# A change to a kernel

A Trainium2 kernel in Tile. Each change is traced through the code before it is run; then its result is given, and at the end why.

## The inputs

From the reference program:

~~~python
kernel_name = 'mk_recurrent_d1_jaxref_r8_f6554f'
_drawn_inputs = setup_inputs
def setup_inputs(seed: int=0):
    np.random.seed(seed)
    _w = jnp.asarray
    def _L0_attn_setup():
        import jax, jax.numpy as jnp
        import numpy as np
        B, L, D = (2, 256, 256)
        H, G, E = (16, 4, 128)
        KV = H // G
        OUT = D
        key = jax.random.key(seed)
        ks = jax.random.split(key, 12)
        s_in = 1.0 / np.sqrt(D)
        s_o = 1.0 / np.sqrt(H * E)
        return {'x': jax.random.normal(ks[0], (B, L, D), jnp.float32), 'Wq': jax.random.normal(ks[1], (D, H * E), jnp.float32) * s_in, 'bq': jnp.zeros((H * E,), jnp.float32), 'Wk': jax.random.normal(ks[2], (D, KV * E), jnp.float32) * s_in, 'bk': jnp.zeros((KV * E,), jnp.float32), 'Wv': jax.random.normal(ks[3], (D, KV * E), jnp.float32) * s_in, 'bv': jnp.zeros((KV * E,), jnp.float32), 'Wo': jax.random.normal(ks[4], (H * E, OUT), jnp.float32) * s_o, 'bo': jnp.zeros((OUT,), jnp.float32), 'gamma': jnp.ones((OUT,), jnp.float32), 'beta': jnp.zeros((OUT,), jnp.float32)}
    _L0_attn_in = _L0_attn_setup()
    def _L0_ffn_setup():
        import jax, jax.numpy as jnp
        import numpy as np
        HIDDEN = 256
        INTER = 1024
        BATCH, LOCAL_SEQ = (2, 512)
        key = jax.random.key(seed)
        k1, k2, k3 = jax.random.split(key, 3)
        h_shard = jax.random.normal(k1, (BATCH, LOCAL_SEQ, HIDDEN), dtype=jnp.float32)
        w_gate_up = jax.random.normal(k2, (2 * INTER, HIDDEN), dtype=jnp.float32) * 0.02
        w_down = jax.random.normal(k3, (HIDDEN, INTER), dtype=jnp.float32) * 0.02
        return {'h_shard': h_shard, 'w_gate_up': w_gate_up, 'w_down': w_down}
    _L0_ffn_in = _L0_ffn_setup()
    _d = {'L0_attn_x': _L0_attn_in['x'], 'L0_attn_Wq': _L0_attn_in['Wq'], 'L0_attn_bq': _L0_attn_in['bq'], 'L0_attn_Wk': _L0_attn_in['Wk'], 'L0_attn_bk': _L0_attn_in['bk'], 'L0_attn_Wv': _L0_attn_in['Wv'], 'L0_attn_bv': _L0_attn_in['bv'], 'L0_attn_Wo': _L0_attn_in['Wo'], 'L0_attn_bo': _L0_attn_in['bo'], 'L0_attn_gamma': _L0_attn_in['gamma'], 'L0_attn_beta': _L0_attn_in['beta'], 'L0_ffn_w_gate_up': _L0_ffn_in['w_gate_up'], 'L0_ffn_w_down': _L0_ffn_in['w_down']}
    _x0 = _d['L0_attn_x']
    _d['L0_attn_x'] = jax.random.normal(jax.random.fold_in(jax.random.key(seed), 1), (4, 512, 256), dtype=_x0.dtype)
    del _x0
    return _d
def setup_inputs(seed=0):
    import zlib
    import numpy as np
    out = dict(_drawn_inputs(seed))
    spreads = {'L0_attn_bq': (0.0, 0.8),
     'L0_attn_bk': (0.0, 0.8),
     'L0_attn_bv': (0.0, 0.8),
     'L0_attn_bo': (0.0, 0.8),
     'L0_attn_gamma': (1.0, 0.6),
     'L0_attn_beta': (0.0, 0.8)}
    factors = {'L0_attn_Wq': 8.0,
     'L0_attn_Wk': 8.0,
     'L0_attn_Wv': 8.0,
     'L0_attn_Wo': 8.0,
     'L0_ffn_w_gate_up': 2.798}
    for name, (base, spread) in spreads.items():
        noise = np.random.default_rng([zlib.crc32(name.encode()), seed]).standard_normal(out[name].shape)
        drawn = base * np.exp(spread * noise) if base else spread * noise
        out[name] = jnp.asarray(drawn.astype(out[name].dtype))
    for name, factor in factors.items():
        out[name] = (out[name] * factor).astype(out[name].dtype)
    return out
~~~

## The kernel

This version passes the check below.

~~~python
import math
from contextlib import ExitStack, contextmanager, nullcontext
import concourse.bass as bass
import concourse.tile as tile
from concourse import mybir
from concourse.bass import ds, ts
from concourse.masks import make_identity
from concourse._compat import with_exitstack
F32 = mybir.dt.float32
F32R = mybir.dt.float32r
AF = mybir.ActivationFunctionType
ALU = mybir.AluOpType
PSUM = bass.MemoryType.PSUM
DRAM = bass.MemoryType.DRAM
P = 128
EPS = 1e-5
MASK = -1e9
HIGHEST = 3.4028235e38
TUNE = {}
@with_exitstack
def kernel_body(
    ctx: ExitStack,
    tc: tile.TileContext,
    x: bass.AP,
    wq: bass.AP,
    bqT: bass.AP,
    wk: bass.AP,
    bkT: bass.AP,
    wv: bass.AP,
    bvT: bass.AP,
    wo: bass.AP,
    bo: bass.AP,
    gamma: bass.AP,
    beta: bass.AP,
    wguT: bass.AP,
    wdT: bass.AP,
    out: bass.AP,
):
    nc = tc.nc
    B, L, D = x.shape
    E = bqT.shape[0]
    H = bqT.shape[1]
    KV = bkT.shape[1]
    G = H // KV
    INTER = wdT.shape[0]
    NT = L // P
    ND = D // P
    NI = INTER // P
    assert E == P and L == 512 and KV * E == 512 and G == 4 and ND == 2
    SCALE = 1.0 / math.sqrt(E)
    const = ctx.enter_context(tc.tile_pool(name="const", bufs=1))
    work = ctx.enter_context(tc.tile_pool(name="work", bufs=2))
    psum = ctx.enter_context(tc.tile_pool(name="psum", bufs=2, space=PSUM))
    dram = ctx.enter_context(tc.tile_pool(name="dram", bufs=1, space=DRAM))
    def pair(tag, bufs, name, n=512):
        return work.tile([P, 2, n], F32R, tag=tag, bufs=bufs, name=name)
    def split_psum(dst, src, bias=None):
        hi, lo = dst[:, 0], dst[:, 1]
        if bias is None:
            first = nc.scalar.copy(hi, src)
            nc.vector.tensor_tensor(lo, src, hi.bitcast(F32), ALU.subtract)
        else:
            first = nc.scalar.activation(hi, src, AF.Identity, bias=bias)
            nc.vector.scalar_tensor_tensor(lo, src, bias, hi.bitcast(F32), ALU.add, ALU.subtract)
        return first
    def product(out_ap, lhs, rhs, first, last, **kw):
        nc.tensor.matmul(out_ap, lhs[0], rhs[0], start=first, stop=False, **kw)
        nc.tensor.matmul(out_ap, lhs[0], rhs[1], start=False, stop=False, **kw)
        nc.tensor.matmul(out_ap, lhs[1], rhs[0], start=False, stop=last, **kw)
    def split_sbuf(dst, src, hi_on, lo_on):
        if hi_on is nc.scalar:
            nc.scalar.copy(dst[0], src)
        else:
            hi_on.tensor_scalar(dst[0], src, 1.0, 1.0, ALU.mult, ALU.mult)
        lo_on.tensor_tensor(dst[1], src, dst[0].bitcast(F32), ALU.subtract)
    def load_w(name, views, hi_on=None, lo_on=None):
        st = work.tile([P, 1024], F32, tag="stage", bufs=2, name=f"st_{name}")
        at = 0
        for v in views:
            n = math.prod(v.shape[1:])
            dst = st[:, ds(at, n)]
            if len(v.shape) == 3:
                dst = dst.rearrange("p (a n) -> p a n", a=v.shape[1])
            nc.sync.dma_start(dst, v)
            at += n
        w = work.tile([P, 2, 1024], F32R, tag="w", bufs=10, name=f"w_{name}")
        n = 512
        for k in range(1024 // n):
            split_sbuf(
                (w[:, 0, ts(k, n)], w[:, 1, ts(k, n)]), st[:, ts(k, n)], hi_on or nc.gpsimd, lo_on or nc.gpsimd
            )
        return w
    def load_x(b, tag):
        t = work.tile([P, NT, D], F32, tag=tag, bufs=2, name=f"x_{b}")
        src = x[b].rearrange("(t p) d -> p t d", p=P)
        if b == 0:
            for i in range(NT):
                (nc.sync, nc.scalar)[i % 2].dma_start(t[:, i], src[:, i])
        else:
            nc.sync.dma_start(t, src)
        return t
    gu_v = wguT.rearrange("(c p) (u f) -> c p u f", p=P, u=2)
    wd_v = wdT.rearrange("(f p) n -> p f n", p=P)
    wq_v = wq.rearrange("(c p) (r g e) -> c g p r e", p=P, r=G, g=KV)
    wo_v = wo.rearrange("(r g e) n -> g e r n", r=G, g=KV)
    def load_first():
        st = work.tile([P, ND, 2, 2, P], F32, tag="stage", bufs=2, name="st_gu0")
        w = work.tile([P, 2, 1024], F32R, tag="w", bufs=10, name="w_gu0")
        wv_ = w.rearrange("p s (c u f n) -> p s c u f n", c=ND, u=2, f=2)
        for f in range(2):
            for c in range(ND):
                (nc.sync, nc.scalar)[c].dma_start(st[:, c, :, f], gu_v[c][:, :, ts(f, P)])
        for f in range(2):
            split_sbuf((wv_[:, 0, :, :, f], wv_[:, 1, :, :, f]), st[:, :, :, f], nc.scalar, nc.gpsimd)
        return w
    xs = {0: load_x(0, "xT")}
    ident = const.tile([P, P], F32, name="ident")
    make_identity(nc, ident)
    mhalf = const.tile([P, NT], F32, name="mhalf")
    nc.gpsimd.memset(mhalf, -0.5)
    warm = const.tile([P, 1], F32, name="warm")
    nc.scalar.activation(warm, mhalf[:, 0:1], AF.Silu)
    mv = const.tile([P, B, NT, 2], F32, name="mv")
    rstd = const.tile([P, B, NT], F32, name="rstd")
    def moments(dst, src, name):
        st = work.tile([P, nc.vector.BN_STATS_DIM], F32, tag="st", bufs=4, name=name)
        nc.vector.bn_stats(st, src)
        nc.vector.bn_aggr(dst, st)
    def inverse_root(dst, var):
        nc.vector.tensor_scalar(dst, var, EPS, 1.0, ALU.add, ALU.mult)
        nc.gpsimd.tensor_tensor(dst, dst, mhalf[:, : dst.shape[1]], ALU.pow)
    def stats(b, t0, t1):
        for t in range(t0, t1):
            moments(mv[:, b, t], xs[b][:, t], f"st_{b}_{t}")
        inverse_root(rstd[:, b, t0:t1], mv[:, b, t0:t1, 1])
    xT_dram = [dram.tile([P, ND, 2, L], F32, tag=f"xT{b}", name=f"xT_dram_{b}") for b in range(B)]
    fin_dram = [dram.tile([P, NT, 3, D], F32, tag=f"fin{b}", name=f"fin_dram_{b}") for b in range(B)]
    def normed(b, t):
        xn = work.tile([P, D], F32, tag="xn", bufs=3, name=f"xn_{b}_{t}")
        nc.vector.tensor_scalar(
            xn, xs[b][:, t], mv[:, b, t, 0:1], rstd[:, b, t : t + 1], ALU.subtract, ALU.mult
        )
        nc.sync.dma_start(fin_dram[b][:, t, 0], xn)
        return xn
    xT = {}
    def transposed(b, t):
        if t == 0:
            xT[b] = [pair("pt", 4, f"xT_{b}_{c}") for c in range(ND)]
        xn = [normed(b, t), normed(b, t + 1)]
        pt = psum.tile([P, ND, 2, P], F32, tag="t", bufs=2, name=f"pxt_{b}_{t}")
        for c in range(ND):
            for k in range(2):
                nc.tensor.transpose(pt[:, c, k], xn[k][:, ts(c, P)], ident)
        for c in range(ND):
            dst = xT[b][c][:, :, ds(t * P, 2 * P)]
            split_psum(dst, pt[:, c].rearrange("p k q -> p (k q)"))
        if t + 2 == NT:
            for c in range(ND):
                nc.sync.dma_start(xT_dram[b][:, c], xT[b][c].bitcast(F32))
    def reload(b):
        xT[b] = [pair("xT", 2, f"xT_{b}_{c}_again") for c in range(ND)]
        for c in range(ND):
            nc.sync.dma_start(xT[b][c].bitcast(F32), xT_dram[b][:, c])
    def x_pair(b, c):
        return xT[b][c][:, 0], xT[b][c][:, 1]
    for t in range(0, NT, 2):
        stats(0, t, t + 2)
        transposed(0, t)
        if t == 0:
            wgu = [load_first()]
    mask = const.tile([P, L], F32, name="mask")
    nc.gpsimd.memset(mask, 0.0)
    nc.gpsimd.affine_select(
        out=mask[:, ds(L - P, P)],
        in_=mask[:, ds(L - P, P)],
        compare_op=ALU.is_ge,
        fill=MASK / SCALE,
        base=0,
        pattern=[[-1, P]],
        channel_multiplier=1,
    )
    for s in range(1, 4):
        wgu.append(
            load_w(
                f"gu{s}",
                [gu_v[c][:, :, ts(s, 256)] for c in range(ND)],
                nc.scalar,
                nc.gpsimd if s == 2 else nc.vector,
            )
        )
    for b in range(1, B):
        xs[b] = load_x(b, ("xT", "xT", "p", "p")[b])
    wd = [load_w(f"d{s}", [wd_v[:, ts(s, 4)]]) for s in range(2)]
    bq_sb = const.tile([P, H], F32, name="bq_sb")
    bk_sb = const.tile([P, KV], F32, name="bk_sb")
    bv_sb = const.tile([P, KV], F32, name="bv_sb")
    bo_sb = const.tile([P, D], F32, name="bo_sb")
    gamma_sb = const.tile([P, D], F32, name="gamma_sb")
    beta_sb = const.tile([P, D], F32, name="beta_sb")
    nc.sync.dma_start(gamma_sb, gamma.partition_broadcast(P))
    nc.sync.dma_start(beta_sb, beta.partition_broadcast(P))
    nc.sync.dma_start(bk_sb, bkT)
    nc.sync.dma_start(bq_sb, bqT)
    nc.sync.dma_start(bv_sb, bvT)
    nc.sync.dma_start(bo_sb, bo.partition_broadcast(P))
    ff_tags = [("s", 2), ("s", 2), ("t", 2), ("t", 2), ("mm", 1), ("c", 1)]
    h_tags = [("q", 6)] * 6 + [("k", 5)] * 2 + [("v", 5)] * 2
    h_last = [("q", 6)] * 2 + [("k", 5)] * 3 + [("v", 5)] * 3
    n_ff, n_h = 0, 0
    latest = {}
    inner = {}
    def gate_up(b, f):
        nonlocal n_ff, n_h
        ps = []
        w = wgu[f // 2]
        for u in range(2):
            tags = ff_tags if b + 1 < B else ff_tags[:4]
            tag, bufs = tags[n_ff % len(tags)]
            n_ff += 1
            ps.append(psum.tile([P, L], F32, tag=tag, bufs=bufs, name=f"pg_{b}_{f}_{u}"))
        parts = 2 if (b, f) == (0, 0) else 1
        n = L // parts
        for m in range(parts):
            for u in range(2):
                for c in range(ND):
                    at = c * 512 + u * 256 + (f % 2) * P
                    hi, lo = x_pair(b, c)
                    product(
                        ps[u][:, ts(m, n)],
                        (w[:, 0, ds(at, P)], w[:, 1, ds(at, P)]),
                        (hi[:, ts(m, n)], lo[:, ts(m, n)]),
                        m == 0 and c == 0,
                        c == ND - 1,
                        skip_group_check=parts > 1,
                    )
        h = work.tile([P, L], F32, tag="ctx", bufs=2, name=f"h_{b}_{f}")
        nc.scalar.activation(h, ps[0], AF.Silu)
        nc.vector.tensor_tensor(h, h, ps[1], ALU.mult)
        tag, bufs = h_tags[n_h % len(h_tags)] if b + 1 < B else h_last[f]
        n_h += 1
        hT = pair(tag, bufs, f"hT_{b}_{f}")
        nc.scalar.copy(hT[:, 0], h)
        nc.vector.tensor_tensor(hT[:, 1], h, hT[:, 0].bitcast(F32), ALU.subtract)
        inner[b, f] = hT
    def down(b, t):
        pd = psum.tile([P, D], F32, tag=f"y{t % 2}", bufs=1, name=f"pd_{b}_{t}")
        for f in range(NI):
            hT = inner[b, f][:, :, ts(t, P)]
            w = wd[f // 4][:, :, ts(f % 4, D)]
            product(pd, (hT[:, 0], hT[:, 1]), (w[:, 0], w[:, 1]), f == 0, f == NI - 1)
        g = work.tile([P, 3, D], F32, tag="gate", bufs=2, name=f"gate_{b}_{t}")
        latest.setdefault("gate", []).append(nc.scalar.activation(g[:, 0], pd, AF.Silu))
        eng = nc.gpsimd if b + 1 < B else nc.vector
        eng.tensor_tensor(g[:, 1], g[:, 0], gamma_sb, ALU.mult)
        eng.tensor_tensor(g[:, 2], g[:, 0], beta_sb, ALU.mult)
        eng.tensor_tensor(g[:, 2], g[:, 2], xs[b][:, t], ALU.add)
        nc.sync.dma_start(fin_dram[b][:, t, 1:], g[:, 1:])
    kT, vv, qT, probs, pT, ctxT = {}, {}, {}, {}, {}, {}
    wqs, wos = {}, {}
    q0, k0 = {}, {}
    banks = ["mm", "c"]
    def free_bank():
        banks.append(banks.pop(0))
        return banks[-1]
    @contextmanager
    def behind(*keys):
        with ExitStack() as stack:
            for k in keys:
                for ins in latest[k]:
                    stack.enter_context(tc.issue_after(ins.ins))
            yield
    def whole(t, tag, bufs, name):
        w = work.tile([P, P], F32, tag=tag, bufs=bufs, name=name)
        nc.gpsimd.tensor_tensor(w, t[:, 0, :P].bitcast(F32), t[:, 1, :P].bitcast(F32), ALU.add)
        return w
    def keys(b, g):
        pk = psum.tile([P, L], F32, tag=free_bank(), bufs=1, name=f"pk_{b}_{g}")
        for c in range(ND):
            at = c * 512 + g * E
            product(pk, (wk_sb[:, 0, ds(at, E)], wk_sb[:, 1, ds(at, E)]), x_pair(b, c), c == 0, c == ND - 1)
        k = pair("k", 5, f"kT_{b}_{g}")
        split_psum(k, pk, bk_sb[:, g : g + 1])
        kT[b, g] = k
        k0[b, g] = whole(k, "k0", 2, f"k0_{b}_{g}")
    def values(b, t):
        pv = psum.tile([P, KV * E], F32, tag=free_bank(), bufs=1, name=f"pv_{b}_{t}")
        for c in range(ND):
            xp = x_pair(b, c)
            product(
                pv,
                (xp[0][:, ts(t, P)], xp[1][:, ts(t, P)]),
                (wv_sb[:, 0, ts(c, 512)], wv_sb[:, 1, ts(c, 512)]),
                c == 0,
                c == ND - 1,
            )
        v = pair("v", 5, f"v_{b}_{t}")
        split_psum(v, pv)
        vv[b, t] = v
    def queries(b, g, r):
        h = r * KV + g
        pq = psum.tile([P, L], F32, tag=free_bank(), bufs=1, name=f"pq_{b}_{h}")
        w = wqs[g]
        for c in range(ND):
            at = c * 512 + r * E
            product(pq, (w[:, 0, ds(at, E)], w[:, 1, ds(at, E)]), x_pair(b, c), c == 0, c == ND - 1)
        q = pair("q", 6, f"qT_{b}_{h}")
        split_psum(q, pq, bq_sb[:, h : h + 1])
        qT[b, g, r] = q
        q0[b, g, r] = whole(q, "q0", 5, f"q0_{b}_{h}")
    pair_p = None
    def scores(b, g, i, r):
        nonlocal pair_p
        n = (i + 1) * P
        k = kT[b, g]
        if r == 0:
            if (b, g, i) == steps[-1]:
                p = pair_p[:, :, 2 * P :]
            elif (b, g, i) == steps[-2]:
                pair_p = work.tile([P, G, 3 * P], F32, tag="p", bufs=2, name="p_last")
                p = pair_p[:, :, : 2 * P]
            else:
                p = work.tile([P, G, n], F32, tag="p", bufs=2, name=f"p_{b}_{g}_{i}")
            least = work.tile([P, G], F32, tag="least", bufs=3, name=f"least_{b}_{g}_{i}")
            total = work.tile([P, G], F32, tag="total", bufs=3, name=f"total_{b}_{g}_{i}")
            probs[b, g, i] = p, least, total
        p, least, total = probs[b, g, i]
        q = qT[b, g, r]
        ps = psum.tile([P, L], F32, tag="s", bufs=2, name=f"ps_{b}_{g}_{i}_{r}")
        if i == 0:
            nc.tensor.matmul(ps[:, :P], q0[b, g, r], k0[b, g], start=True, stop=True)
        else:
            product(
                ps[:, :n],
                (q[:, 0, ts(i, P)], q[:, 1, ts(i, P)]),
                (k[:, 0, :n], k[:, 1, :n]),
                True,
                True,
            )
        pr = p[:, r]
        nc.vector.tensor_tensor_reduce(
            pr,
            ps[:, :n],
            mask[:, ds(L - n, n)],
            scale=-SCALE,
            scalar=HIGHEST,
            op0=ALU.add,
            op1=ALU.min,
            accum_out=least[:, r : r + 1],
        )
        with behind("gate") if (b, g, i) == (0, 0, 0) else nullcontext():
            exp = nc.scalar.activation(
                pr,
                pr,
                AF.Exp,
                bias=least[:, r : r + 1],
                scale=-1.0,
                accum_out=total[:, r : r + 1],
            )
        if r == 0:
            latest["exp"] = []
        latest["exp"].append(exp)
        if (b, g) == (B - 1, KV - 1):
            latest[f"exp{i}"] = latest["exp"]
        latest["dve"] = [nc.vector.reciprocal(total[:, r : r + 1], total[:, r : r + 1])]
        latest["pool"] = [nc.gpsimd.tensor_scalar(pr, pr, total[:, r : r + 1], 1.0, ALU.mult, ALU.mult)]
    def transposed_probs(b, g, i, j):
        p = probs[b, g, i][0]
        pt = psum.tile([P, G, P], F32, tag="t", bufs=2, name=f"pt_{b}_{g}_{i}_{j}")
        for r in range(G):
            nc.tensor.transpose(pt[:, r], p[:, r, ts(j, P)], ident)
        t = pair("pt", 4, f"pT_{b}_{g}_{i}_{j}")
        split_psum(t, pt.rearrange("p r q -> p (r q)"))
        pT[b, g, i, j] = t
    def weighted(b, g, i, j):
        if j == 0:
            tag = "mm" if (b, g, i) == steps[-1] else "c"
            ctxT[b, g, i] = psum.tile([P, G * P], F32, tag=tag, bufs=1, name=f"pc_{b}_{g}_{i}")
        pc = ctxT[b, g, i]
        t = pT.pop((b, g, i, j))
        v = vv[b, j][:, :, ts(g, E)]
        product(pc, (v[:, 0], v[:, 1]), (t[:, 0], t[:, 1]), j == 0, j == i)
        if j == i:
            c = pair("stage" if (b, g, i) == steps[-1] else "ctx", 2, f"ctxT_{b}_{g}_{i}")
            latest["ctx"] = [split_psum(c, pc, bv_sb[:, g : g + 1])]
            ctxT[b, g, i] = c
    acc, ys = {}, {}
    mv2 = const.tile([P, B, NT, 2], F32, name="mv2")
    def projected(b, g, i, r):
        if g == 0 and r == 0 and i % 2 == 0:
            acc[b, i // 2] = psum.tile([P, 2, D], F32, tag=f"y{i // 2}", bufs=1, name=f"py_{b}_{i // 2}")
        py = acc[b, i // 2][:, i % 2]
        c = ctxT[b, g, i]
        product(
            py,
            (c[:, 0, ts(r, P)], c[:, 1, ts(r, P)]),
            (wos[g][:, 0, ts(r, D)], wos[g][:, 1, ts(r, D)]),
            g == 0 and r == 0 and i % 2 == 0,
            g == KV - 1 and r == G - 1,
            skip_group_check=True,
        )
        if g == KV - 1 and r == G - 1:
            if b not in ys:
                ys[b] = work.tile([P, NT, D], F32, tag="stage", bufs=2, name=f"y_{b}")
            nc.vector.tensor_tensor(ys[b][:, i], py, bo_sb, ALU.add)
    def activated(b, tiles):
        t0, t1 = min(tiles), max(tiles) + 1
        nc.scalar.activation(ys[b][:, t0:t1], ys[b][:, t0:t1], AF.Gelu)
    fin = {}
    def load_fin(b, t):
        fin[b, t] = work.tile([P, 3, D], F32, tag="gate", bufs=2, name=f"fin_{b}_{t}")
        nc.sync.dma_start(fin[b, t], fin_dram[b][:, t])
    def finished(b, t, last):
        y = ys[b][:, t]
        f = fin.pop((b, t))
        (nc.vector if last else nc.gpsimd).tensor_tensor(y, y, f[:, 0], ALU.add)
        moments(mv2[:, b, t], y, f"st2_{b}_{t}")
        rs = work.tile([P, 1], F32, tag="rs2", name=f"rs2_{b}_{t}")
        inverse_root(rs, mv2[:, b, t, 1:2])
        nc.vector.scalar_tensor_tensor(y, y, mv2[:, b, t, 0:1], f[:, 1], ALU.subtract, ALU.mult)
        nc.vector.scalar_tensor_tensor(y, y, rs, f[:, 2], ALU.mult, ALU.add)
        nc.sync.dma_start(out[b].rearrange("(t p) d -> t p d", p=P)[t], y)
    for b in range(1, B):
        stats(b, 0, NT)
    wk_sb = load_w("k", [wk.rearrange("(c p) n -> p c n", p=P)])
    wv_sb = load_w("v", [wv.rearrange("(c p) n -> p c n", p=P)])
    def load_group(g, half=None):
        if half != 1:
            wqs[g] = load_w(f"q{g}", [wq_v[c, g] for c in range(ND)])
        if half != 0:
            wos[g] = load_w(f"o{g}", [wo_v[g]])
    load_group(0)
    steps = []
    for b in range(B):
        for g in range(KV):
            order = range(NT)
            if (b, g) == (B - 1, KV - 1):
                order = reversed(order)
            steps += [(b, g, i) for i in order]
    for b in range(B):
        for f in range(NI):
            gate_up(b, f)
            if b > 0 and f < NT:
                down(b - 1, f)
            if b + 1 < B:
                if f in (3, 5):
                    transposed(b + 1, f - 3)
                if b + 2 == B and f == NI - 1:
                    reload(0)
            elif f == 1:
                keys(0, 0)
            elif f < 2:
                pass
            elif f < 6:
                queries(0, 0, f - 2)
            elif f == 6:
                values(0, 0)
            else:
                keys(0, 1)
    for t in range(NT):
        down(B - 1, t)
    for r in range(G):
        scores(0, 0, 0, r)
        if r > 1:
            keys(0, r)
    values(0, 1)
    banks = ["mm"]
    load_group(1)
    def ahead(b, g, n):
        if g == 0 and n + 1 < NT and (b, n) != (0, 0):
            yield values, (b, n + 1)
        if g + 1 < KV:
            yield queries, (b, g + 1, n)
        elif b + 1 < B:
            if n == 0:
                reload(b + 1)
            yield keys, (b + 1, n)
            yield queries, (b + 1, 0, n)
            if n == NT - 1:
                yield values, (b + 1, 0)
    def load_group_behind(g, half):
        with behind("pool"):
            load_group(g, half)
    def finished_behind(b, t):
        with behind("pool", "dve"):
            finished(b, t, False)
    def activated_behind(b, tiles):
        with behind(TUNE.get("gelu_behind", "ctx")):
            activated(b, tiles)
    for s, (b, g, i) in enumerate(steps[:-2]):
        n = s % NT
        chunks = []
        for m, (f, a) in enumerate(ahead(b, g, n)):
            chunks.append((0.01 + 0.3 * m, f, a))
        for r in range(G):
            chunks.append((0.05 + 0.17 * r, scores, steps[s + 1] + (r,)))
            if s + 3 == len(steps):
                chunks.append((0.05 + 0.17 * r + 0.1, scores, steps[s + 2] + (r,)))
        for j in range(i + 1):
            chunks.append((0.2 + 0.4 * j / (i + 1), transposed_probs, (b, g, i, j)))
            chunks.append((0.45 + 0.5 * j / (i + 1), weighted, (b, g, i, j)))
        if s > 0:
            for r in range(G):
                chunks.append((0.1 + 0.12 * r, projected, steps[s - 1] + (r,)))
        if b > 0:
            if (g, n) == TUNE.get("gelu_at", (0, NT - 1)):
                chunks.append((TUNE.get("gelu_pos", 0.0), activated_behind, (b - 1, range(NT))))
                chunks.append((0.6, load_fin, (b - 1, 0)))
            elif g == TUNE.get("fin_g", 1):
                if n + 1 < NT:
                    chunks.append((0.6, load_fin, (b - 1, n + 1)))
                chunks.append((TUNE.get("fin_pos", 0.7), finished_behind, (b - 1, n)))
        if b == 0 and g + 2 < KV and n in (1, 2):
            chunks.append((0.9, load_group_behind, (g + 2, n - 1)))
        for _, f, a in sorted(chunks, key=lambda c: c[0]):
            f(*a)
    before, s1, s0 = steps[-3:]
    for j in range(s1[2] + 1):
        transposed_probs(*s1, j)
    for j in range(s0[2] + 1):
        transposed_probs(*s0, j)
    load_fin(B - 1, steps[-4][2])
    with behind("exp1", "exp0"):
        activated(B - 1, [steps[-4][2]])
    finished(B - 1, steps[-4][2], True)
    for r in range(G):
        projected(*before, r)
        if r == 1:
            for j in range(s1[2] + 1):
                weighted(*s1, j)
    for j in range(s0[2] + 1):
        weighted(*s0, j)
    load_fin(B - 1, before[2])
    activated(B - 1, [before[2]])
    for r in range(G):
        projected(*s1, r)
    finished(B - 1, before[2], True)
    for r in range(G):
        projected(*s0, r)
    for _, _, t in (s1, s0):
        load_fin(B - 1, t)
        activated(B - 1, [t])
        finished(B - 1, t, True)
def kernel(
    L0_attn_x,
    L0_attn_Wq,
    L0_attn_bq,
    L0_attn_Wk,
    L0_attn_bk,
    L0_attn_Wv,
    L0_attn_bv,
    L0_attn_Wo,
    L0_attn_bo,
    L0_attn_gamma,
    L0_attn_beta,
    L0_ffn_w_gate_up,
    L0_ffn_w_down,
):
    import numpy as _np
    import concourse.bacc as _bacc
    from concourse.bass_utils import run_bass_kernel_spmd as _run
    given = {
        "x": L0_attn_x,
        "wq": L0_attn_Wq,
        "bqT": _np.asarray(L0_attn_bq).reshape(-1, P).T,
        "wk": L0_attn_Wk,
        "bkT": _np.asarray(L0_attn_bk).reshape(-1, P).T,
        "wv": L0_attn_Wv,
        "bvT": _np.asarray(L0_attn_bv).reshape(-1, P).T,
        "wo": L0_attn_Wo,
        "bo": L0_attn_bo,
        "gamma": L0_attn_gamma,
        "beta": L0_attn_beta,
        "wguT": _np.asarray(L0_ffn_w_gate_up).T,
        "wdT": _np.asarray(L0_ffn_w_down).T,
    }
    nc = _bacc.Bacc("TRN2", target_bir_lowering=False, num_devices=1, dynamic_dma_scratch_size=1024)
    arrays, args = {}, []
    for name, a in given.items():
        a = _np.ascontiguousarray(a)
        arrays[f"in_{name}_dram"] = a
        args.append(
            nc.dram_tensor(f"in_{name}_dram", a.shape, mybir.dt.from_np(a.dtype), kind="ExternalInput").ap()
        )
    shape = arrays["in_x_dram"].shape
    args.append(nc.dram_tensor("out_0_dram", shape, F32, kind="ExternalOutput").ap())
    with tile.TileContext(nc, schedule_with_timeline_sim=True) as tc:
        kernel_body(tc, *args)
    r = _run(nc, [arrays], core_ids=[0])
    return r.results[0]["out_0_dram"]
~~~

## The check

Each version is built for the chip and then run in the instruction-level simulator with its race detector on. The run must end, and the outputs must be finite and agree with the reference within bounds. A version can fail by a data race, a semaphore race, a deadlock, NaN or inf, wrong values, a read of memory that it has not written, or a refusal by the build. The simulator fills memory that was never written with NaN and refuses most reads of bytes that still belong to an earlier tile. Tile gives a tile its slot at its first write; tiles of one tag take their slots in the order in which the code first writes them, while other ready work may be reordered; a deadlock over slots is found when the kernel is built. The race detector takes semaphore waits and drains, with what follows from them, as order. Queue order serves between TensorE's matmuls and transposes, except in the row-tile case below; on another engine it does not order a compute instruction's write after an earlier compute instruction's read, whatever the distance. It also counts as data races, when nothing orders them, two engines on one PSUM bank and 32-partition quadrant, reads included; two matmuls from different row tiles of one tiling mode into one bank and quadrant; and two Pool instructions in which different Q7 cores both read or both write the same 16 partitions, the cores being counted from each operand's start partition. A wait on an engine's compute instruction covers its earlier compute instructions. Most reads of SBUF or PSUM bytes last written under another tensor's name are refused, padding included.

## Change 1, to the kernel above

~~~diff
--- before.py
+++ after.py
@@ -14,6 +14,7 @@
 DRAM = bass.MemoryType.DRAM
 P = 128
 EPS = 1e-5
+S = 32
 MASK = -1e9
 HIGHEST = 3.4028235e38
 TUNE = {}
@@ -67,6 +68,10 @@
         nc.tensor.matmul(out_ap, lhs[0], rhs[0], start=first, stop=False, **kw)
         nc.tensor.matmul(out_ap, lhs[0], rhs[1], start=False, stop=False, **kw)
         nc.tensor.matmul(out_ap, lhs[1], rhs[0], start=False, stop=last, **kw)
+    mhalf = const.tile([P, NT], F32, name="mhalf")
+    nc.gpsimd.memset(mhalf, -0.5)
+    warm = const.tile([P, 1], F32, name="warm")
+    nc.scalar.activation(warm, mhalf[:, 0:1], AF.Silu)
     def split_sbuf(dst, src, hi_on, lo_on):
         if hi_on is nc.scalar:
             nc.scalar.copy(dst[0], src)
@@ -90,36 +95,38 @@
                 (w[:, 0, ts(k, n)], w[:, 1, ts(k, n)]), st[:, ts(k, n)], hi_on or nc.gpsimd, lo_on or nc.gpsimd
             )
         return w
-    def load_x(b, tag):
-        t = work.tile([P, NT, D], F32, tag=tag, bufs=2, name=f"x_{b}")
-        src = x[b].rearrange("(t p) d -> p t d", p=P)
-        if b == 0:
-            for i in range(NT):
-                (nc.sync, nc.scalar)[i % 2].dma_start(t[:, i], src[:, i])
+    p_tiles = [const.tile([P, NT, L], F32, name=f"p{k}") for k in range(2)]
+    def clear(p, n):
+        for t in range(NT - 1):
+            nc.gpsimd.memset(p[:, t, ds(n - P + (t + 1) * S, P - (t + 1) * S)], 0.0)
+    def load_x(b):
+        if b < 2:
+            t = work.tile([P, NT, D], F32, tag="xT", bufs=2, name=f"x_{b}")
         else:
-            nc.sync.dma_start(t, src)
+            t = p_tiles[0][:, ts(b - 2, 2)].rearrange("p a n -> p (a n)").rearrange("p (t d) -> p t d", d=D)
+        if b > 0:
+            nc.sync.dma_start(t, x[b].rearrange("(t p) d -> p t d", p=P))
         return t
     gu_v = wguT.rearrange("(c p) (u f) -> c p u f", p=P, u=2)
     wd_v = wdT.rearrange("(f p) n -> p f n", p=P)
     wq_v = wq.rearrange("(c p) (r g e) -> c g p r e", p=P, r=G, g=KV)
     wo_v = wo.rearrange("(r g e) n -> g e r n", r=G, g=KV)
-    def load_first():
-        st = work.tile([P, ND, 2, 2, P], F32, tag="stage", bufs=2, name="st_gu0")
-        w = work.tile([P, 2, 1024], F32R, tag="w", bufs=10, name="w_gu0")
-        wv_ = w.rearrange("p s (c u f n) -> p s c u f n", c=ND, u=2, f=2)
-        for f in range(2):
-            for c in range(ND):
-                (nc.sync, nc.scalar)[c].dma_start(st[:, c, :, f], gu_v[c][:, :, ts(f, P)])
-        for f in range(2):
-            split_sbuf((wv_[:, 0, :, :, f], wv_[:, 1, :, :, f]), st[:, :, :, f], nc.scalar, nc.gpsimd)
-        return w
-    xs = {0: load_x(0, "xT")}
+    xs = {0: load_x(0)}
+    st_first = work.tile([P, ND, 2, 2, P], F32, tag="stage", bufs=2, name="st_gu0")
+    def load_first(f):
+        for c in range(ND):
+            nc.sync.dma_start(st_first[:, c, :, f], gu_v[c][:, :, ts(f, P)])
+    for t in range(0, NT, 2):
+        for k in range(2):
+            nc.sync.dma_start(xs[0][:, t + k], x[0, ts(t + k, P)])
+        load_first(t // 2)
+    w_first = work.tile([P, 2, 1024], F32R, tag="w", bufs=10, name="w_gu0")
+    def split_first(f):
+        v = w_first.rearrange("p s (c u f n) -> p s c u f n", c=ND, u=2, f=2)
+        for c in range(ND):
+            split_sbuf((v[:, 0, c, :, f], v[:, 1, c, :, f]), st_first[:, c, :, f], nc.scalar, nc.gpsimd)
     ident = const.tile([P, P], F32, name="ident")
     make_identity(nc, ident)
-    mhalf = const.tile([P, NT], F32, name="mhalf")
-    nc.gpsimd.memset(mhalf, -0.5)
-    warm = const.tile([P, 1], F32, name="warm")
-    nc.scalar.activation(warm, mhalf[:, 0:1], AF.Silu)
     mv = const.tile([P, B, NT, 2], F32, name="mv")
     rstd = const.tile([P, B, NT], F32, name="rstd")
     def moments(dst, src, name):
@@ -136,7 +143,7 @@
     xT_dram = [dram.tile([P, ND, 2, L], F32, tag=f"xT{b}", name=f"xT_dram_{b}") for b in range(B)]
     fin_dram = [dram.tile([P, NT, 3, D], F32, tag=f"fin{b}", name=f"fin_dram_{b}") for b in range(B)]
     def normed(b, t):
-        xn = work.tile([P, D], F32, tag="xn", bufs=3, name=f"xn_{b}_{t}")
+        xn = work.tile([P, D], F32, tag="xn", bufs=2, name=f"xn_{b}_{t}")
         nc.vector.tensor_scalar(
             xn, xs[b][:, t], mv[:, b, t, 0:1], rstd[:, b, t : t + 1], ALU.subtract, ALU.mult
         )
@@ -163,22 +170,26 @@
             nc.sync.dma_start(xT[b][c].bitcast(F32), xT_dram[b][:, c])
     def x_pair(b, c):
         return xT[b][c][:, 0], xT[b][c][:, 1]
-    for t in range(0, NT, 2):
-        stats(0, t, t + 2)
-        transposed(0, t)
-        if t == 0:
-            wgu = [load_first()]
+    stats(0, 0, 1)
+    stats(0, 1, 2)
+    transposed(0, 0)
+    split_first(0)
+    stats(0, 2, 4)
+    transposed(0, 2)
+    split_first(1)
+    wgu = [w_first]
     mask = const.tile([P, L], F32, name="mask")
     nc.gpsimd.memset(mask, 0.0)
-    nc.gpsimd.affine_select(
-        out=mask[:, ds(L - P, P)],
-        in_=mask[:, ds(L - P, P)],
-        compare_op=ALU.is_ge,
-        fill=MASK / SCALE,
-        base=0,
-        pattern=[[-1, P]],
-        channel_multiplier=1,
-    )
+    for r in range(G):
+        nc.gpsimd.affine_select(
+            out=mask[ts(r, S), ds(L - S, S)],
+            in_=mask[ts(r, S), ds(L - S, S)],
+            compare_op=ALU.is_ge,
+            fill=MASK / SCALE,
+            base=0,
+            pattern=[[-1, S]],
+            channel_multiplier=1,
+        )
     for s in range(1, 4):
         wgu.append(
             load_w(
@@ -189,14 +200,14 @@
             )
         )
     for b in range(1, B):
-        xs[b] = load_x(b, ("xT", "xT", "p", "p")[b])
+        xs[b] = load_x(b)
     wd = [load_w(f"d{s}", [wd_v[:, ts(s, 4)]]) for s in range(2)]
     bq_sb = const.tile([P, H], F32, name="bq_sb")
     bk_sb = const.tile([P, KV], F32, name="bk_sb")
     bv_sb = const.tile([P, KV], F32, name="bv_sb")
     bo_sb = const.tile([P, D], F32, name="bo_sb")
-    gamma_sb = const.tile([P, D], F32, name="gamma_sb")
-    beta_sb = const.tile([P, D], F32, name="beta_sb")
+    gb_sb = work.tile([P, 2, D], F32, tag="q0", bufs=2, name="gb_sb")
+    gamma_sb, beta_sb = gb_sb[:, 0], gb_sb[:, 1]
     nc.sync.dma_start(gamma_sb, gamma.partition_broadcast(P))
     nc.sync.dma_start(beta_sb, beta.partition_broadcast(P))
     nc.sync.dma_start(bk_sb, bkT)
@@ -204,13 +215,21 @@
     nc.sync.dma_start(bv_sb, bvT)
     nc.sync.dma_start(bo_sb, bo.partition_broadcast(P))
     ff_tags = [("s", 2), ("s", 2), ("t", 2), ("t", 2), ("mm", 1), ("c", 1)]
-    h_tags = [("q", 6)] * 6 + [("k", 5)] * 2 + [("v", 5)] * 2
-    h_last = [("q", 6)] * 2 + [("k", 5)] * 3 + [("v", 5)] * 3
-    n_ff, n_h = 0, 0
+    def h_tiles(b):
+        if b % 2 == 0 or b + 1 == B:
+            for k in range(2 if b % 2 == 0 else 1):
+                t = work.tile([P, G, 2, L], F32R, tag="q", bufs=2, name=f"hq_{b}_{k}")
+                yield from (t[:, r] for r in range(G))
+        else:
+            yield from (pair("k", 4, f"hk_{b}_{k}") for k in range(4))
+        if b % 2:
+            yield from (pair("v", 5, f"hv_{b}_{k}") for k in range(4))
+    n_ff = 0
+    places = None
     latest = {}
     inner = {}
     def gate_up(b, f):
-        nonlocal n_ff, n_h
+        nonlocal n_ff, places
         ps = []
         w = wgu[f // 2]
         for u in range(2):
@@ -236,9 +255,9 @@
         h = work.tile([P, L], F32, tag="ctx", bufs=2, name=f"h_{b}_{f}")
         nc.scalar.activation(h, ps[0], AF.Silu)
         nc.vector.tensor_tensor(h, h, ps[1], ALU.mult)
-        tag, bufs = h_tags[n_h % len(h_tags)] if b + 1 < B else h_last[f]
-        n_h += 1
-        hT = pair(tag, bufs, f"hT_{b}_{f}")
+        if f == 0:
+            places = h_tiles(b)
+        hT = next(places)
         nc.scalar.copy(hT[:, 0], h)
         nc.vector.tensor_tensor(hT[:, 1], h, hT[:, 0].bitcast(F32), ALU.subtract)
         inner[b, f] = hT
@@ -269,19 +288,18 @@
                 for ins in latest[k]:
                     stack.enter_context(tc.issue_after(ins.ins))
             yield
-    def whole(t, tag, bufs, name):
-        w = work.tile([P, P], F32, tag=tag, bufs=bufs, name=name)
-        nc.gpsimd.tensor_tensor(w, t[:, 0, :P].bitcast(F32), t[:, 1, :P].bitcast(F32), ALU.add)
-        return w
+    def whole(dst, t):
+        nc.gpsimd.tensor_tensor(dst, t[:, 0].bitcast(F32), t[:, 1].bitcast(F32), ALU.add)
     def keys(b, g):
         pk = psum.tile([P, L], F32, tag=free_bank(), bufs=1, name=f"pk_{b}_{g}")
         for c in range(ND):
             at = c * 512 + g * E
             product(pk, (wk_sb[:, 0, ds(at, E)], wk_sb[:, 1, ds(at, E)]), x_pair(b, c), c == 0, c == ND - 1)
-        k = pair("k", 5, f"kT_{b}_{g}")
+        k = pair("k", 4, f"kT_{b}_{g}")
         split_psum(k, pk, bk_sb[:, g : g + 1])
         kT[b, g] = k
-        k0[b, g] = whole(k, "k0", 2, f"k0_{b}_{g}")
+        k0[b, g] = work.tile([P, P], F32, tag="k0", bufs=2, name=f"k0_{b}_{g}")
+        whole(k0[b, g], k[:, :, :P])
     def values(b, t):
         pv = psum.tile([P, KV * E], F32, tag=free_bank(), bufs=1, name=f"pv_{b}_{t}")
         for c in range(ND):
@@ -303,44 +321,45 @@
         for c in range(ND):
             at = c * 512 + r * E
             product(pq, (w[:, 0, ds(at, E)], w[:, 1, ds(at, E)]), x_pair(b, c), c == 0, c == ND - 1)
-        q = pair("q", 6, f"qT_{b}_{h}")
-        split_psum(q, pq, bq_sb[:, h : h + 1])
-        qT[b, g, r] = q
-        q0[b, g, r] = whole(q, "q0", 5, f"q0_{b}_{h}")
-    pair_p = None
-    def scores(b, g, i, r):
-        nonlocal pair_p
+        if r == 0:
+            qT[b, g] = work.tile([P, 2, L // S, G, S], F32R, tag="q", bufs=2, name=f"qT_{b}_{g}")
+            q0[b, g] = work.tile([P, NT, G, S], F32, tag="q0", bufs=2, name=f"q0_{b}_{g}")
+        q = qT[b, g][:, :, :, r]
+        split_psum(q, pq.rearrange("p (t n) -> p t n", n=S), bq_sb[:, h : h + 1])
+        whole(q0[b, g][:, :, r], q[:, :, :NT])
+    def scores(b, g, i, t):
         n = (i + 1) * P
+        seen = i * P + (t + 1) * S
         k = kT[b, g]
-        if r == 0:
-            if (b, g, i) == steps[-1]:
-                p = pair_p[:, :, 2 * P :]
-            elif (b, g, i) == steps[-2]:
-                pair_p = work.tile([P, G, 3 * P], F32, tag="p", bufs=2, name="p_last")
-                p = pair_p[:, :, : 2 * P]
+        if t == 0:
+            if (b, g, i) in steps[-3:]:
+                p = work.tile([P, NT, n], F32, tag="w", bufs=10, name=f"p_{b}_{g}_{i}")
+                clear(p, n)
             else:
-                p = work.tile([P, G, n], F32, tag="p", bufs=2, name=f"p_{b}_{g}_{i}")
-            least = work.tile([P, G], F32, tag="least", bufs=3, name=f"least_{b}_{g}_{i}")
-            total = work.tile([P, G], F32, tag="total", bufs=3, name=f"total_{b}_{g}_{i}")
+                p = p_tiles[steps.index((b, g, i)) % 2][:, :, L - n :]
+            least = work.tile([P, NT], F32, tag="least", bufs=3, name=f"least_{b}_{g}_{i}")
+            total = work.tile([P, NT], F32, tag="total", bufs=3, name=f"total_{b}_{g}_{i}")
             probs[b, g, i] = p, least, total
         p, least, total = probs[b, g, i]
-        q = qT[b, g, r]
-        ps = psum.tile([P, L], F32, tag="s", bufs=2, name=f"ps_{b}_{g}_{i}_{r}")
+        r = t
+        ps = psum.tile([P, L], F32, tag="s", bufs=2, name=f"ps_{b}_{g}_{i}_{t}")
         if i == 0:
-            nc.tensor.matmul(ps[:, :P], q0[b, g, r], k0[b, g], start=True, stop=True)
+            q = q0[b, g][:, t].rearrange("p r n -> p (r n)")
+            nc.tensor.matmul(ps[:, :seen], q, k0[b, g][:, :seen], start=True, stop=True)
         else:
+            q = qT[b, g][:, :, i * NT + t].rearrange("p s r n -> p s (r n)")
             product(
-                ps[:, :n],
-                (q[:, 0, ts(i, P)], q[:, 1, ts(i, P)]),
-                (k[:, 0, :n], k[:, 1, :n]),
+                ps[:, :seen],
+                (q[:, 0], q[:, 1]),
+                (k[:, 0, :seen], k[:, 1, :seen]),
                 True,
                 True,
             )
-        pr = p[:, r]
+        pr = p[:, t, :seen]
         nc.vector.tensor_tensor_reduce(
             pr,
-            ps[:, :n],
-            mask[:, ds(L - n, n)],
+            ps[:, :seen],
+            mask[:, L - seen :],
             scale=-SCALE,
             scalar=HIGHEST,
             op0=ALU.add,
@@ -365,11 +384,11 @@
         latest["pool"] = [nc.gpsimd.tensor_scalar(pr, pr, total[:, r : r + 1], 1.0, ALU.mult, ALU.mult)]
     def transposed_probs(b, g, i, j):
         p = probs[b, g, i][0]
-        pt = psum.tile([P, G, P], F32, tag="t", bufs=2, name=f"pt_{b}_{g}_{i}_{j}")
-        for r in range(G):
-            nc.tensor.transpose(pt[:, r], p[:, r, ts(j, P)], ident)
+        pt = psum.tile([P, G, NT, S], F32, tag="t", bufs=2, name=f"pt_{b}_{g}_{i}_{j}")
+        for t in range(NT):
+            nc.tensor.transpose(pt[:, :, t], p[:, t, ts(j, P)], ident)
         t = pair("pt", 4, f"pT_{b}_{g}_{i}_{j}")
-        split_psum(t, pt.rearrange("p r q -> p (r q)"))
+        latest["pT"] = [split_psum(t, pt.rearrange("p r t n -> p (r t n)"))]
         pT[b, g, i, j] = t
     def weighted(b, g, i, j):
         if j == 0:
@@ -386,15 +405,16 @@
     acc, ys = {}, {}
     mv2 = const.tile([P, B, NT, 2], F32, name="mv2")
     def projected(b, g, i, r):
-        if g == 0 and r == 0 and i % 2 == 0:
-            acc[b, i // 2] = psum.tile([P, 2, D], F32, tag=f"y{i // 2}", bufs=1, name=f"py_{b}_{i // 2}")
-        py = acc[b, i // 2][:, i % 2]
+        first = g == 0 and r == 0 and i < 2
+        if first:
+            acc[b, i] = psum.tile([P, 2, D], F32, tag=f"y{i}", bufs=1, name=f"py_{b}_{i}")
+        py = acc[b, i % 2][:, i // 2]
         c = ctxT[b, g, i]
         product(
             py,
             (c[:, 0, ts(r, P)], c[:, 1, ts(r, P)]),
             (wos[g][:, 0, ts(r, D)], wos[g][:, 1, ts(r, D)]),
-            g == 0 and r == 0 and i % 2 == 0,
+            first,
             g == KV - 1 and r == G - 1,
             skip_group_check=True,
         )
@@ -406,8 +426,8 @@
         t0, t1 = min(tiles), max(tiles) + 1
         nc.scalar.activation(ys[b][:, t0:t1], ys[b][:, t0:t1], AF.Gelu)
     fin = {}
-    def load_fin(b, t):
-        fin[b, t] = work.tile([P, 3, D], F32, tag="gate", bufs=2, name=f"fin_{b}_{t}")
+    def load_fin(b, t, tag="gate"):
+        fin[b, t] = work.tile([P, 3, D], F32, tag=tag, bufs=2, name=f"fin_{b}_{t}")
         nc.sync.dma_start(fin[b, t], fin_dram[b][:, t])
     def finished(b, t, last):
         y = ys[b][:, t]
@@ -458,6 +478,8 @@
                 keys(0, 1)
     for t in range(NT):
         down(B - 1, t)
+    for p in p_tiles:
+        clear(p, L)
     for r in range(G):
         scores(0, 0, 0, r)
         if r > 1:
@@ -490,17 +512,16 @@
         n = s % NT
         chunks = []
         for m, (f, a) in enumerate(ahead(b, g, n)):
-            chunks.append((0.01 + 0.3 * m, f, a))
+            chunks.append((TUNE.get("a0", 0.01) + TUNE.get("a1", 0.3) * m, f, a))
         for r in range(G):
-            chunks.append((0.05 + 0.17 * r, scores, steps[s + 1] + (r,)))
-            if s + 3 == len(steps):
-                chunks.append((0.05 + 0.17 * r + 0.1, scores, steps[s + 2] + (r,)))
+            for m in range(1, 4 if s + 4 == len(steps) else 2 if s + 4 < len(steps) else 0):
+                chunks.append((TUNE.get("s0", 0.05) + TUNE.get("s1", 0.17) * r + 0.1 * (m - 1), scores, steps[s + m] + (r,)))
         for j in range(i + 1):
-            chunks.append((0.2 + 0.4 * j / (i + 1), transposed_probs, (b, g, i, j)))
-            chunks.append((0.45 + 0.5 * j / (i + 1), weighted, (b, g, i, j)))
+            chunks.append((TUNE.get("t0", 0.2) + TUNE.get("t1", 0.4) * j / (i + 1), transposed_probs, (b, g, i, j)))
+            chunks.append((TUNE.get("w0", 0.45) + TUNE.get("w1", 0.5) * j / (i + 1), weighted, (b, g, i, j)))
         if s > 0:
             for r in range(G):
-                chunks.append((0.1 + 0.12 * r, projected, steps[s - 1] + (r,)))
+                chunks.append((TUNE.get("o0", 0.1) + TUNE.get("o1", 0.12) * r, projected, steps[s - 1] + (r,)))
         if b > 0:
             if (g, n) == TUNE.get("gelu_at", (0, NT - 1)):
                 chunks.append((TUNE.get("gelu_pos", 0.0), activated_behind, (b - 1, range(NT))))
@@ -513,15 +534,16 @@
             chunks.append((0.9, load_group_behind, (g + 2, n - 1)))
         for _, f, a in sorted(chunks, key=lambda c: c[0]):
             f(*a)
-    before, s1, s0 = steps[-3:]
+    third, before, s1, s0 = steps[-4:]
+    for m, st in enumerate((third, before, s1, s0)):
+        load_fin(B - 1, st[2], ("gate", "xT")[m // 2])
     for j in range(s1[2] + 1):
         transposed_probs(*s1, j)
     for j in range(s0[2] + 1):
         transposed_probs(*s0, j)
-    load_fin(B - 1, steps[-4][2])
     with behind("exp1", "exp0"):
-        activated(B - 1, [steps[-4][2]])
-    finished(B - 1, steps[-4][2], True)
+        activated(B - 1, [third[2]])
+    finished(B - 1, third[2], False)
     for r in range(G):
         projected(*before, r)
         if r == 1:
@@ -529,15 +551,13 @@
                 weighted(*s1, j)
     for j in range(s0[2] + 1):
         weighted(*s0, j)
-    load_fin(B - 1, before[2])
     activated(B - 1, [before[2]])
     for r in range(G):
         projected(*s1, r)
-    finished(B - 1, before[2], True)
+    finished(B - 1, before[2], False)
     for r in range(G):
         projected(*s0, r)
     for _, _, t in (s1, s0):
-        load_fin(B - 1, t)
         activated(B - 1, [t])
         finished(B - 1, t, True)
 def kernel(
~~~

### Trace

**Step 1, inventory.**
- `S = 32`. `mhalf`, `warm` and the Silu move earlier.
- `p_tiles` (two const tiles, [128,4,512]) and `clear` replace tag `p`. `load_x` puts x_2 and x_3 in `p_tiles[0]`.
- `load_first` is split into loads and `split_first`. Tag `xn` goes from 3 to 2 slots.
- `affine_select` runs four times on 32 partitions each.
- gamma and beta move to `gb_sb`, tag `q0`. `h_tiles` uses tags `q` (2 slots of 16 KiB), `k` (4) and `v` (5).
- `whole` takes a destination. `queries` writes slice r of the shared tiles `qT[b, g]` and `q0[b, g]`.
- `scores` is indexed by t, with `seen` columns. The last three steps take `p` from tag `w`.
- `transposed_probs` writes `pt[:, :, t]`. `projected` uses `acc[b, i % 2][:, i // 2]`.
- `load_fin` gains a tag. `clear` runs after `down`. Loop positions come from `TUNE`, which is `{}`. The tail is reordered.

**Step 2, space.** Does SBUF still fit?
- Work in bytes: stage 8192, w 81920, pt 16384, xT 8192, xn 2048, ctx 8192, q 32768, k 16384, v 20480, gate 6144, q0 4096, k0 1024. That is 205824.
- Small tags padded to 32 bytes: st 128, least 96, total 96, rs2 64, giving 206208.
- Const: p tiles 16384, mask 2048, bo 1024, ident 512, and about 512 of small tiles, giving 20480.
- The sum is 226688 against 229376 less the requested 1024 of scratch, about 228,200. It fits by about 1,500 bytes.

**Step 3, mask and columns.** Partition 32r+n holds head r, query i·128+32t+n. `seen = i*P+(t+1)*S`, so the last 32 score columns are keys i·128+32t+m. `mask[:, L - seen :]` ends in the 32-column triangle, and each `affine_select` keeps n−m ≥ 0. For i=0, t=0, seen=32; for i=3, t=3, seen=512. The values are right.

**Step 4, padding of p.** `transposed_probs` reads all 128 columns of block j=i for every t. For t=0, columns n−96..n−1 were not written by `pr`. `clear(p, L)` zeroes 416..511 for t=0, 448..511 for t=1, 480..511 for t=2. The view `[:, :, L - n :]` always ends at 511, and no `pr` passes its own `seen`, so the zeros survive each reuse. The `w`-tag tiles get `clear(p, n)` at t==0. Closed by these two calls.

**Step 5, x_2 and x_3 in `p_tiles[0]`.** Rows 0-1 and 2-3 hold 1024 floats each. Their last read is `tensor_tensor(g[:, 2], g[:, 2], xs[b][:, t], ALU.add)` in `down(B - 1, t)`, written before the `clear` loop. It is one tile, so Tile orders these as ordinary overlaps.

**Step 6, `h_tiles`.** b=0 takes two q tiles of four places, b=1 four k and four v, b=2 two q, b=3 one q and four v. `hq_3_0` needs the slot of `hq_2_0`, read until `down(2, 3)`. That `down` uses banks y0 and y1 and needs nothing from `gate_up(3, ...)`, so it can be scheduled ahead. `qT_0_0` takes the slot of `hq_2_1`. No cycle appears.

**Step 7, small Pool operands.** The selects at start partitions 32, 64 and 96 count cores from their own start, so core 0 writes partitions 32-47, which core 2 writes in `memset(mask, 0.0)`. That pair overlaps in bytes, and Tile tracks the dependency. Later full-width Pool work such as the `gu2` split touches the same partitions in other tiles with no visible data edge. The printed lines do not close this; it stays possible.

**Step 8, projection banks.** y0 holds i=0 and i=2, y1 holds i=1 and i=3. Only i<2 at g=0, r=0 starts. i=2 and i=3 come later in ascending order, find clear bits and overwrite. This matches the PSUM page of the Trainium skill on a single `first_mm` per bank with disjoint columns.

**Step 9, who fills `q0` and `qT` before `scores`?** Formerly `scores(b, g, i, r)` needed head r only. Now `q = q0[b, g][:, t].rearrange("p r n -> p (r n)")` reads all four heads for every t. Head r is written by `whole(q0[b, g][:, :, r], ...)` in `queries(b, g, r)`.

First group: `queries(0, 0, 0..3)` run at f=2..5 of the last b, before `scores(0, 0, 0, 0)`. Complete.

Within one b, for example (0,0,3): `ahead` yields `values` only while n+1<4, so at n=3 `queries(0, 1, 3)` is m=0, at position 0.01. `scores(0, 1, 0, 0)` is at 0.05. Complete.

**Step 10, the crossing to the next b.** Take s=15, (b,g,i)=(0,3,3), n=3. `g + 1 < KV` is false, so the branch `elif b + 1 < B` yields three items:
- m=0, `keys(1, 3)`, position 0.01.
- m=1, `queries(1, 0, 3)`, position 0.01+0.3=0.31.
- m=2, `values(1, 0)`, position 0.61.

The scores of steps[16]=(1,0,0) sit at 0.05, 0.22, 0.39 and 0.56. After sorting, `scores(1, 0, 0, 0)` and `scores(1, 0, 0, 1)` are issued before `queries(1, 0, 3)`. Earlier n=0,1,2 wrote heads 0, 1 and 2 only.

The matmul for t=0 uses `q0[1, 0][:, 0]`, columns r=3 included: 32 columns that no instruction has written under that tile. Could Tile delay the matmul? Dependencies follow the order in which the code traces accesses, so the later `whole` becomes a write after this read, and the reader goes first. Under the former code head 3 was read at 0.56, after 0.31, which is why its order was sound.

**Step 11, what those bytes hold.** Tag `q0` has 2 slots, already passed through `gb_sb`, `q0_0_0` to `q0_0_3`. `q0_1_0` is the sixth tile, so its r=3 bytes belong to an earlier tile. The simulator refuses such a read; it neither gives NaN nor runs on to wrong values. It recurs at the crossings to b=2 and b=3.

**Step 12, the tail.** At s=len−4, m=1..3 scores i=2,1,0 into three `w` slots, free after `wk_sb`, `wv_sb` and `wqs[0]` have had their last use. `load_fin` of the last two uses `xT`, 3072 bytes in 4096. No further fault.

**Step 13, forecast.** The read of head 3 at s=15 follows on every schedule, since the code order makes it precede its writer. The Pool partition question of step 7 is only possible. The forecast is a refused read of bytes still held by an earlier `q0` tile.

Verdict before the run: it reads memory that it has not written, or goes out of bounds (chance of passing: 4 in 100).

### Result

The version read memory that it had not written, or went out of bounds.

~~~text
RuntimeError: Attempt to read data for sbuf tensor q0_1_0_2821 (id: 257) accessed memory that's potentially conflicting with
  - q0_0_2_2070 (line 326, id: 198)
~~~

## Trying a fix

Steps 10 and 11 found this: the refused `q0_1_0` bytes still belong to `q0_0_2`, because `scores(1, 0, 0, 0)` at 0.05 precedes head 3 at 0.31. Putting `queries(b + 1, 0, n)` first in `ahead` covers all three crossings without moving `keys` past any reader.

~~~diff
--- before.py
+++ after.py
@@ -496,6 +496,6 @@
             if n == 0:
                 reload(b + 1)
+            yield queries, (b + 1, 0, n)
             yield keys, (b + 1, n)
-            yield queries, (b + 1, 0, n)
             if n == NT - 1:
                 yield values, (b + 1, 0)
~~~

Head 3 is now written at 0.01, before the scores at 0.05, at every crossing. `reload(b + 1)` still precedes both calls at n=0; `keys(b + 1, 0)` finishes at that same step, and `keys(b + 1, 3)` at 0.31 is not read until g=3. No tile or bank is added. The remaining risk is the Pool core question of step 7, or a late race in the reordered tail, which the refusal may have hidden. Chance of passing: 72 in 100.

The patched version passed the check.

The pass confirms that issuing `queries` first removes the refused read at every crossing; it cures the fault and adds no tile. Head 3's write is now traced before the read, so Tile orders the matmul behind it. The patched version was not run on a chip. The swap holds at all four steps of g=3, though only n=3 needs it, and it moves `keys(b + 1, n)` from 0.01 to 0.31. The position given in `chunks.append` could have been changed for n=3 alone.

## Why change 1 failed

The deciding rule, from the check's text, is that most reads of bytes that still belong to an earlier tile are refused, the matmul's here among them. A writer traced after its reader is ordered behind that read and cannot supply it.

The original lines had the same order of `keys` and `queries`, but `q0[b, g, r]` was one tile per head, and head 3 was first read at 0.56.

By the code, a chip would multiply stale head-3 queries in the matmuls for t=0 and t=1 at each batch crossing, giving wrong results (not run).

The trace in hindsight. The forecast before the run was right. Step 10 decided it by sorting the positions at s=15, and step 11 placed the stale bytes correctly.

The recount confirms 226688 bytes against about 228,200, the clear ranges, the three `w` slots freed for the tail, and crossings at s=15, 31 and 47.

Step 7 left open the Pool selects on partitions 32, 64 and 96. The patched version keeps them. The race detector counts two Pool instructions in which different Q7 cores both read or both write the same 16 partitions as a race when nothing orders them, and reported none, which settles the question for the check; no run on a chip was made. The doubts on space and slot cycles in steps 2 and 6 are settled for the build by the same pass. Step 6's claim that `down(2, ...)` can be scheduled ahead of its written place rests on the check's text, by which other ready work may be reordered.

To carry over. When per-head tiles are merged into one tile that each consumer reads across all heads, check at every group and batch crossing that the last head's producer is issued before the first consumer, not merely before that head's former consumer.
